# A change to a kernel

A Trainium2 kernel in raw Bass. Each change is traced through the code before it is run; then its result is given, and at the end why.

## The inputs

From the reference program:

~~~python
kernel_name = 'mk_prb_d1_jaxref_r8_591e25'
~~~

The reference program's inputs, by name, type and shape:

~~~text
L0_attn_x: float32 [8, 256, 128]
L0_attn_WQ: float32 [16, 8, 128]
L0_attn_WK: float32 [16, 8, 128]
L0_attn_WV: float32 [16, 8, 128]
L0_attn_WO: float32 [128, 128]
L0_attn_gamma: float32 [128]
L0_attn_beta: float32 [128]
L0_ffn_expert_tokens: float32 [8, 128]
L0_ffn_W1: float32 [8, 128, 512]
L0_ffn_b1: float32 [8, 512]
L0_ffn_W2: float32 [8, 512, 512]
L0_ffn_b2: float32 [8, 512]
L0_ffn_W3: float32 [8, 512, 128]
L0_ffn_b3: float32 [8, 128]
~~~

## The kernel

This version passes the check below. Parts that the changes do not touch are left out, as marked.

~~~python
import numpy as np
import concourse.bass as bass
from concourse import mybir
F32 = mybir.dt.float32
F32R = mybir.dt.float32r
BF16 = mybir.dt.bfloat16
I32 = mybir.dt.int32
U32 = mybir.dt.uint32
ALU = mybir.AluOpType
ACT = mybir.ActivationFunctionType
AX = mybir.AxisListType
NTOK, D, HID, NEXP = 2048, 128, 512, 8
NTT = NTOK // 128
# ... lines 14 to 20 stand in the diff
C_P, C_PM = 1668, 1669
# ... lines 22 to 28 stand in the diff
    c = np.zeros((128, C_N), np.float32)
    p = np.arange(128)
    c[:, C_ID:C_ID + 128] = np.eye(128)
    c[:, C_MASK:C_MASK + 128] = p[None, :] >= p[:, None]
    same = (p[:, None] // 8) == (p[None, :] // 8)
    c[:, C_BLK:C_BLK + 128] = same
    c[:, C_CEN:C_CEN + 128] = np.eye(128) - same / 8.0
    c[:, C_AVG:C_AVG + 128] = same / 8.0
    ex = np.arange(0, 8, 2, dtype=np.float32) / np.float32(8)
    angle = np.power(np.float32(10.0), np.float32(-4.0) * ex).astype(np.float32)
    pos = np.arange(SEQ, dtype=np.float32)
    ang = (pos[None, :] * angle[(p % 8) // 2][:, None]).astype(np.float32).astype(np.float64)
    sgn = np.where(p % 2 == 0, -1.0, 1.0)[:, None]
    g = (1.0 - 2.0 ** (-5.0 - (p // 8)))[:, None]
    up, down = g ** pos[None, :], g ** -pos[None, :].astype(np.float64)
    for n, t in enumerate((np.cos(ang) * up, np.sin(ang) * sgn * up, np.cos(ang) * down, np.sin(ang) * sgn * down)):
        c[:, C_TAB + 256 * n:C_TAB + 256 * (n + 1)] = t
    for m in range(4):
        c[:, C_HM + m] = ((p // 8) % 4) == m
    c[:, C_P] = p
    c[:, C_PM] = p % 32
    c[:, C_IT:C_IT + NTP] = np.arange(NTP)
# ... lines 51 to 56 stand in the diff
    b[:, B_ONE:B_ONE + 128] = 1
    b[:, B_LM:B_LM + 64] = (e[None, :] < e[:, None]).reshape(1, 64)
    return c, b
class Queue:
    def __init__(self, sem):
        self.sem, self.n, self.ops = sem, 0, []
    def __call__(self, fn, *needs, sig=True):
        self.ops.append((fn, [x for x in needs if x is not None], sig))
        if sig:
            self.n += 1
            return (self.sem, self.n)
    def dma(self, fn, done, *needs):
        self.ops.append((fn, [x for x in needs if x is not None], done.sem))
        done.n += 16
        return (done.sem, done.n)
    def emit(self, eng):
        seen = {}
        for fn, needs, sig in self.ops:
            for sem, value in needs:
                if seen.get(sem.name, 0) < value:
                    eng.wait_ge(sem, value)
                    seen[sem.name] = value
            ins = fn()
            if sig is True:
                ins.then_inc(self.sem, 1)
            elif sig is not False:
                ins.then_inc(sig, 16)
class DmaSem:
    def __init__(self, sem):
        self.sem, self.n = sem, 0
def moe_retention_kernel(nc, x, wqkv, wvo, gb, etokT, w1, w2, w3, bias, cf, cb, out):
    def at(name, cols, dt, off, parts=128):
        return nc.alloc_sbuf_tensor_at(name, [parts, cols], dt, offset=off)
    R0 = 16512
    W2H, W2L = R0, R0 + 65536
    W1H, W1L, W3O = R0 + 131072, R0 + 147456, R0 + 163840
    BO = R0 + 180224
    F0 = BO + 4608
    w2h = at("w2h", 8 * 2048, F32R, W2H)
    w2l = at("w2l", 8 * 2048, F32R, W2L)
    w1h = at("w1h", 8 * 512, F32R, W1H)
    w1l = at("w1l", 8 * 512, F32R, W1L)
    w3s = at("w3s", 8 * 512, F32, W3O)
    ball = at("ball", 1152, F32R, BO)
    o = F0
    ident = at("ident", 128, F32, o); o += 512
    gidx = at("gidx", NTP, U32, o); o += 160
    sidx = at("sidx", NTP, U32, o); o += 160
    ex = at("ex", NTP, F32, o); o += 160
    exi = at("exi", NTP, I32, o); o += 160
    pm = at("pm", 1, F32, o); o += 32
    stg = [at(f"stg{i}", 512, F32, o + 2048 * i) for i in range(4)]; o += 8192
    G0 = o
    xg = [at(f"xg{i}", 128, F32, (o if i < 2 else G0 - 4096 - 1024) + 512 * i) for i in range(4)]; o += 1024
    xh = [at(f"xh{i}", 128, F32R, o + 1024 * i) for i in range(2)]
    xl = [at(f"xl{i}", 128, F32R, o + 512 + 1024 * i) for i in range(2)]; o += 2048
    g1 = at("g1", 512, F32, o); o += 2048
    h1h = at("h1h", 512, F32R, o); o += 2048
    h1l = at("h1l", 512, F32R, o); o += 2048
    g2 = at("g2", 512, F32, o); o += 2048
    h2t = [at(f"h2t{i}", 512, F32, o + 2048 * i) for i in range(2)]; o += 4096
    ys = [at(f"ys{i}", 128, F32, o + 512 * i) for i in range(2)]; o += 1024
    sel = [at(f"sel{i}", 128, F32R, G0 - 8192 + 512 * i) for i in range(5)]
# ... lines 120 to 126 stand in the diff
    gbt = at("gbt", 2, F32, o); o += 32
    et = at("et", 8, F32, o); o += 32
    xr = at("xr", 256, F32, o); o += 1024
    vs = at("vs", 128, F32, o); o += 512
    rt = at("rt", 256, F32, o); o += 1024
# ... lines 132 to 158 stand in the diff
    dst = at("dst", 32, F32, o); o += 128
    dsi = at("dsi", 32, I32, o); o += 128
    dhi = at("dhi", 32, I32, o); o += 128
    dlo = at("dlo", 32, I32, o); o += 128
    dtf = at("dtf", 32, F32, o); o += 128
    dpf = at("dpf", 32, F32, o); o += 128
# ... lines 165 to 184 stand in the diff
    hm = lambda m: small[:, m:m + 1]
    pcol = small[:, C_P - C_HM:C_P - C_HM + 1]
    pmcol = small[:, C_PM - C_HM:C_PM - C_HM + 1]
    iot = small[:, C_IT - C_HM:C_IT - C_HM + NTP]
    k128 = small[:, C_K - C_HM:C_K - C_HM + 16]
    lm8 = small[:, C_L - C_HM:C_L - C_HM + 64]
    b_io, b_tri, b_one = (cbs[:, 128 * i:128 * i + 128] for i in range(3))
    b_lm = cbs[:, B_LM:B_LM + 64]
    S = lambda name: nc.alloc_semaphore(name)
    pe, act, dve, pool, sp = (Queue(S(f"q_{n}")) for n in ("pe", "act", "dve", "pool", "sp"))
    d_const, d_x, d_xn = DmaSem(S("d_const")), DmaSem(S("d_x")), DmaSem(S("d_xn"))
    d_bias, d_w3, d_base = DmaSem(S("d_bias")), DmaSem(S("d_w3")), DmaSem(S("d_base"))
    d_xr = DmaSem(S("d_xr"))
    d_stg = [DmaSem(S(f"d_stg{i}")) for i in range(4)]
    d_g = [DmaSem(S(f"d_g{i}")) for i in range(4)]
    d_s = DmaSem(S("d_s"))
    V, A, G, T = nc.vector, nc.scalar, nc.gpsimd, nc.tensor
    xt = x.rearrange("(t p) d -> p t d", p=128)
    xv = xn[:].rearrange("p (t d) -> p t d", d=128)
    d_x4 = [DmaSem(S(f"d_x{i}")) for i in range(4)]
# ... lines 205 to 220 stand in the diff
        for c in range(4):
            pieces.append((w2src[e, c], w2h[:, e * 2048 + c * 512:][:, 0:512], w2l[:, e * 2048 + c * 512:][:, 0:512]))
        pieces.append((w1[e], w1h[:, e * 512:(e + 1) * 512], w1l[:, e * 512:(e + 1) * 512]))
# ... lines 224 to 229 stand in the diff
        src, hi, lo = pieces[i]
# ... lines 231 to 237 stand in the diff
            last_lo[b] = pool(lambda: G.tensor_tensor(lo, stg[b][:], hi, ALU.subtract), h)
            w_done["p"] = last_lo[b]
    e_eps = dve(lambda: V.memset(eps[:], 1e-5))
    for t in range(16):
        e = dve(lambda t=t: V.bn_stats(st[:, 6 * t:6 * t + 6], xn[:, 128 * t:128 * t + 128]), e_x[t // 4])
    for t in range(16):
        e = dve(lambda t=t: V.bn_aggr(mv[:, 2 * t:2 * t + 2], st[:, 6 * t:6 * t + 6]), e)
    mvv = mv[:].rearrange("p (t k) -> p t k", k=2)
    e = act(lambda: A.activation(rstd[:], mvv[:, :, 1], ACT.Sqrt, bias=eps[:]), e)
    e = dve(lambda: V.reciprocal(rstd[:], rstd[:]), e)
    e_xn = []
    for t in range(16):
        e_xn.append(dve(lambda t=t: V.tensor_scalar(xn[:, 128 * t:128 * t + 128], xn[:, 128 * t:128 * t + 128],
# ... lines 251 to 266 stand in the diff
    state = {}
    r3 = lambda ap, a, b: ap.rearrange("p (a b) -> p a b", a=a, b=b)
    def dispatch():
        def step(fn, *needs):
            state["e"] = dve(fn, state.get("e"), *needs)
        scv = r3(sc[:], 16, 8)
        s_oth = scv.unsqueeze(2).to_broadcast([128, 16, 8, 8])
        s_own = scv.unsqueeze(3).to_broadcast([128, 16, 8, 8])
        four = lambda a: a.rearrange("p (t e f) -> p t e f", t=16, e=8)
        step(lambda: V.tensor_copy(sc[:], ps[5][:, 0:128]), e_sc, e_st)
        step(lambda: V.tensor_tensor(four(gt[:]), s_oth, s_own, ALU.is_gt))
        yield
        step(lambda: V.tensor_tensor(four(eq[:]), s_oth, s_own, ALU.is_equal))
        yield
        step(lambda: V.tensor_tensor(r3(eq[:], 16, 64), r3(eq[:], 16, 64),
                                     b_lm.unsqueeze(1).to_broadcast([128, 16, 64]), ALU.mult), e_cb)
# ... lines 283 to 288 stand in the diff
        pe(lambda: T.matmul(ps[5][:, 0:128], b_tri, msk[:], start=True, stop=False, skip_group_check=True), e_m, sig=False)
        for t in range(16):
            e_p = pe(lambda t=t: T.matmul(
                r3(ps[5][:, 8 * (t + 1):136], 16 - t, 8), b_one,
                mv3[:, t:t + 1, :].to_broadcast([128, 16 - t, 8]), start=False, stop=(t == 15), skip_group_check=True))
        yield
        step(lambda: V.tensor_copy(ne[:], ps[5][:, 128:136]), e_p)
        step(lambda: V.tensor_tensor(r3(cm[:], 8, 16), ne[:].unsqueeze(2).to_broadcast([128, 8, 16]),
                                     k128.unsqueeze(1).to_broadcast([128, 8, 16]), ALU.is_gt))
        step(lambda: V.tensor_reduce(ce[:], r3(cm[:], 8, 16), AX.X, ALU.add))
        step(lambda: V.tensor_tensor(r3(cm[:, 0:64], 8, 8), ce[:].unsqueeze(1).to_broadcast([128, 8, 8]),
                                     r3(lm8, 8, 8), ALU.mult))
        step(lambda: V.tensor_reduce(be[:], r3(cm[:, 0:64], 8, 8), AX.X, ALU.add))
        step(lambda: V.scalar_tensor_tensor(r3(s0[:], 16, 8), be[:].unsqueeze(1).to_broadcast([128, 16, 8]), 128.0,
                                            r3(ps[5][:, 0:128], 16, 8), ALU.mult, ALU.add))
        yield
        step(lambda: V.scalar_tensor_tensor(s1[:], s0[:], 1.0, msk[:], ALU.add, ALU.mult))
        step(lambda: V.tensor_reduce(dst[:, 0:16], r3(s1[:], 16, 8), AX.X, ALU.max))
        step(lambda: V.tensor_scalar(dst[:, 0:16], dst[:, 0:16], -1.0, None, ALU.add))
        step(lambda: V.scalar_tensor_tensor(s1[:], s0[:], -8192.0, msk[:], ALU.add, ALU.mult))
        step(lambda: V.tensor_reduce(dst[:, 16:32], r3(s1[:], 16, 8), AX.X, ALU.min))
        step(lambda: V.tensor_scalar(dst[:, 16:32], dst[:, 16:32], 8192.0, None, ALU.add))
        step(lambda: V.tensor_copy(dsi[:], dst[:]))
        step(lambda: V.tensor_scalar(dhi[:], dsi[:], 7, None, ALU.logical_shift_right))
        step(lambda: V.tensor_scalar(dlo[:], dsi[:], 127, None, ALU.bitwise_and))
        step(lambda: V.tensor_copy(dtf[:], dhi[:]))
        step(lambda: V.tensor_copy(dpf[:], dlo[:]))
        step(lambda: V.memset(ex[:], 0.0))
        for e_ in range(1, 8):
            step(lambda e_=e_: V.scalar_tensor_tensor(ex[:], iot, be[:, e_:e_ + 1], ex[:], ALU.is_ge, ALU.add))
# ... lines 319 to 327 stand in the diff
                                                      ALU.is_equal, ALU.mult))
            e = dve(lambda i=i, k=k: V.tensor_scalar(bt[k][:, NTP:2 * NTP], iot, dtf[:, i:i + 1], pcol,
# ... lines 330 to 339 stand in the diff
        step(lambda: V.tensor_scalar(tbe[:], tbh[:, 0:NTP], 0.0, 4096.0, ALU.is_equal, ALU.mult))
        step(lambda: V.tensor_tensor(tbe[:], tbe[:], tbg[:], ALU.add))
# ... lines 342 to 387 stand in the diff
                          R.get(("cross", b - 1)))
# ... lines 389 to 413 stand in the diff
        R["cen", b] = pe(lambda: mm(ps[7][:, 0:256], ccen, rt[:]), R["rt", b], R.get(("base", b - 1)))
        R["sq", b] = act(lambda: A.activation(sq[:], ps[7][:, 0:256], ACT.Square), R["cen", b], R.get(("var", b - 1)))
    def var(b):
        R["var", b] = pe(lambda: mm(ps[7][:, 256:512], cavg, sq[:]), R["sq", b])
        e = act(lambda: A.activation(rs[:], ps[7][:, 256:512], ACT.Sqrt, bias=eps[:]), R["var", b], R.get(("rn", b - 1)))
        e = dve(lambda: V.reciprocal(rs[:], rs[:]), e)
        e = dve(lambda: V.scalar_tensor_tensor(rn[:], ps[7][:, 0:256], gbt[:, 0:1], rs[:], ALU.mult, ALU.mult), e,
# ... lines 421 to 475 stand in the diff
    W = {}
    def gather(t):
        X["g", t] = pool.dma(lambda: nc.gpsimd.indirect_dma_start(
            xg[t % 4][:], None, xnd, bass.IndirectOffsetOnAxis(ap=gidx[:, t:t + 1], axis=0)),
            d_g[t % 4], X.get(("xT", t - 4)), state["e"], e_st, *attn_end, *(weights if t == 2 else []))
    def xtrans(t):
        X["xT", t] = pe(lambda: T.transpose(ps[5][:, 0:128], xg[t % 4][:], ident[:]), X["g", t], X.get(("xl", t - 1)))
        h = act(lambda: A.copy(xh[t % 2][:], ps[5][:, 0:128]), X["xT", t], X.get(("L1", t - 2)))
        X["xl", t] = dve(lambda: V.tensor_tensor(xl[t % 2][:], ps[5][:, 0:128], xh[t % 2][:], ALU.subtract), h)
        X["sel", t] = dve(lambda: V.tensor_scalar(sel[t % 5][0:64, :], ex[0:64, t:t + 1].to_broadcast([64, 128]),
                                                  pm[0:64, :], None, ALU.is_equal), X.get(("L3", t - 5)), *attn_end, *weights)
    def loadreg(t):
        regs[t] = nc.tensor.value_load(exi[0:1, t:t + 1], min_val=0, max_val=7)
    def layer1(t):
        bank = ps[0]
        n = t % 2
        def rhs(w):
            return w[:, bass.ds(regs[t] * 512, 512)]
        def first():
            if t < 2:
                loadreg(t)
            return mm(bank[:], sel[t % 5][0:64, :], ball[0:64, 0:512], True, False)
        pe(first, X["sel", t], X["xl", t], X.get(("g1", t - 1)), *weights, sig=False)
        pe(lambda: mm(bank[:], xh[n][:], rhs(w1l), False, False), sig=False)
        pe(lambda: mm(bank[:], xl[n][:], rhs(w1h), False, False), sig=False)
        X["L1", t] = pe(lambda: mm(bank[:], xh[n][:], rhs(w1h), False, True))
        X["g1", t] = act(lambda: A.activation(g1[:], bank[:], ACT.Gelu), X["L1", t], X.get(("T1", t - 1)))
    def trans1(t):
        for c in range(4):
            X["T1", t] = pe(lambda c=c: T.transpose(ps[1][:, 128 * c:128 * c + 128], g1[:, 128 * c:128 * c + 128],
                                                    ident[:]), X["g1", t], X.get(("h1l", t - 1)))
        h = act(lambda: A.copy(h1h[:], ps[1][:]), X["T1", t], X.get(("L2", t - 1)))
        X["h1l", t] = dve(lambda: V.tensor_tensor(h1l[:], ps[1][:], h1h[:], ALU.subtract), h, X.get(("L2", t - 1)))
    def layer2(t):
        bank = ps[2]
        n = t % 2
        def rhs(w, c):
            return w[:, bass.ds(regs[t] * 2048 + 512 * c, 512)]
        pe(lambda: mm(bank[:], sel[t % 5][0:64, :], ball[0:64, 512:1024], True, False), X.get(("g2", t - 1)), sig=False)
        for c in range(4):
            cc = slice(128 * c, 128 * c + 128)
            pe(lambda c=c, cc=cc: mm(bank[:], h1h[:, cc], rhs(w2l, c), False, False), X["h1l", t], sig=False)
            pe(lambda c=c, cc=cc: mm(bank[:], h1l[:, cc], rhs(w2h, c), False, False), sig=False)
            X["L2", t] = pe(lambda c=c, cc=cc: mm(bank[:], h1h[:, cc], rhs(w2h, c), False, c == 3))
            if c == 1 and t + 2 < NT:
                pe(lambda: loadreg(t + 2), sig=False)
        X["g2", t] = act(lambda: A.activation(g2[:], bank[:], ACT.Gelu), X["L2", t], X.get(("T2", t - 1)))
    def trans2(t):
        for c in range(4):
            X["T2", t] = pe(lambda c=c: T.transpose(ps[3][:, 128 * c:128 * c + 128], g2[:, 128 * c:128 * c + 128],
                                                    ident[:]), X["g2", t], X.get(("h2", t - 1)))
        X["h2", t] = dve(lambda: V.tensor_copy(h2t[t % 2][:], ps[3][:]), X["T2", t], X.get(("L3", t - 2)))
    def layer3(t):
        bank = ps[4][:, 0:128]
        n = t % 2
        def rhs(c):
            return w3s[:, bass.ds(regs[t] * 512 + 128 * c, 128)]
        pe(lambda: mm(bank, sel[t % 5][0:64, :], ball[0:64, 1024:1152], True, False), X.get(("ys", t - 1)), sig=False)
        for c in range(4):
            X["L3", t] = pe(lambda c=c: mm(bank, h2t[n][:, 128 * c:128 * c + 128], rhs(c), False, c == 3), X["h2", t])
        X["ys", t] = dve(lambda: V.tensor_scalar(ys[n][:], bank, 0.5, None, ALU.mult), X["L3", t], X.get(("add", t - 2)))
    def scatter(t):
        X["add", t] = pool.dma(lambda: nc.gpsimd.indirect_dma_start(
            out, bass.IndirectOffsetOnAxis(ap=sidx[:, t:t + 1], axis=0), ys[t % 2][:], None,
            bounds_check=NTOK - 1, oob_is_err=False, compute_op=ALU.add),
            d_s, X["ys", t], X.get(("add", t - 1)), *attn_end)
    gather(0)
    gather(1)
    xtrans(0)
    layer1(0)
    gather(2)
    gather(3)
    xtrans(1)
    trans1(0)
    layer1(1)
    xtrans(2)
    for t in range(NT):
        if t + 4 < NT:
            gather(t + 4)
        layer2(t)
# ... lines 556 to 567 left out
    pool.ops.append((lambda: None, [X["add", NT - 1]], False))
    with nc.Block() as block:
        @block.sync
        def _(eng):
            sp.emit(eng)
        @block.scalar
        def _(eng):
            act.emit(eng)
        @block.vector
        def _(eng):
            dve.emit(eng)
        @block.gpsimd
        def _(eng):
            pool.emit(eng)
        @block.tensor
        def _(eng):
            pe.emit(eng)
def kernel(**inputs):
# ... lines 586 to 589 left out
    wqT = a["L0_attn_WQ"].reshape(128, 128).T
    wkT = a["L0_attn_WK"].reshape(128, 128).T
    wvT = a["L0_attn_WV"].reshape(128, 128).T
    cf, cb = constants()
    arrays = {
# ... lines 595 to 597 left out
        "gb": np.stack([a["L0_attn_gamma"], a["L0_attn_beta"]], axis=1),
        "etokT": a["L0_ffn_expert_tokens"].T,
        "w1": a["L0_ffn_W1"], "w2": a["L0_ffn_W2"], "w3": a["L0_ffn_W3"],
        "bias": np.concatenate([a["L0_ffn_b1"], a["L0_ffn_b2"], a["L0_ffn_b3"]], axis=1),
        "cf": cf, "cb": cb,
# ... lines 603 to 611 left out
~~~

## The check

Each version is built for the chip and then run in the instruction-level simulator with its race detector on. The run must end, and the outputs must be finite and agree with the reference within bounds. A version can fail by a data race, a semaphore race, a deadlock, NaN or inf, wrong values, a read of memory that it has not written, or a refusal by the build. The simulator fills memory that was never written with NaN and refuses most reads of bytes that still belong to an earlier tile.

## Change 1, to the kernel above

~~~diff
--- before.py
+++ after.py
@@ -14,7 +14,7 @@
 NB, SEQ, NHEAD = 8, 256, 16
 NT = 39
 NTP = 40
-LATE = 2
+LATE = 3
 C_ID, C_MASK, C_BLK, C_CEN, C_AVG = 0, 128, 256, 384, 512
 C_TAB = 640
 C_HM = 1664
@@ -22,7 +22,8 @@
 C_IT = 1670
 C_K = 1710
 C_L = 1726
-C_N = 1790
+C_REP = 1790
+C_N = 2302
 B_IO, B_TRI, B_ONE, B_LM = 0, 128, 256, 384
 B_N = 448
 def constants():
@@ -51,6 +52,9 @@
     c[:, C_K:C_K + 16] = 128 * np.arange(16)
     e = np.arange(8)
     c[:, C_L:C_L + 64] = (e[None, :] < e[:, None]).reshape(1, 64)
+    m, part, u = p // 32, (p // 8) % 4, p % 8
+    for n, use in enumerate((part < 2, part >= 2, part % 2 == 0, part % 2 == 1)):
+        c[:, C_REP + 128 * n:C_REP + 128 * (n + 1)] = ((p[:, None] % 32) == (8 * m + u)[None, :]) & use[None, :]
     b = np.zeros((128, B_N), np.float32)
     b[:, B_IO:B_IO + 128] = p[None, :]
     b[:, B_TRI:B_TRI + 128] = p[:, None] < p[None, :]
@@ -120,7 +124,7 @@
     assert o <= 229368
     o = G0
     cs = at("cs", 512, F32, o); o += 2048
-    small = at("small", C_N - C_HM, F32, o); o += 512
+    small = at("small", C_REP - C_HM, F32, o); o += 512
     cbs = at("cbs", B_N, BF16, o); o += 896
     wq = at("wq", 512, F32, o); o += 2048
     wv = at("wv", 256, F32, o); o += 1024
@@ -132,27 +136,25 @@
     sq = at("sq", 256, F32, o); o += 1024
     rs = at("rs", 256, F32, o); o += 1024
     rn = at("rn", 256, F32, o); o += 1024
-    ob = [at(f"ob{i}", 256, F32, o + 1024 * i) for i in range(2)]; o += 2048
-    qr0 = at("qr0", 256, F32, o); o += 1024
-    kr0 = at("kr0", 256, F32, o); o += 1024
+    ob = [at(f"ob{i}", 256, F32, o) for i in range(1)] * 2; o += 1024
+    qr = [at("qr0", 256, F32, o), at("qr1", 256, F32, o + 1024)]; o += 2048
+    kr = [at("kr0", 256, F32, o), at("kr1", 256, F32, o + 1024)]; o += 2048
     st = at("st", 96, F32, o); o += 384
     mv = at("mv", 32, F32, o); o += 128
     rstd = at("rstd", 16, F32, o); o += 64
     eps = at("eps", 1, F32, o); o += 32
     assert o <= 229368, o
-    A0 = W2H + 49152
-    xn = at("xn", 2048, F32, A0)
-    xnt = at("xnt", 2048, F32, A0 + 8192)
+    A0 = W2H + 40960
+    B0 = W2L + 40960
+    C0, D0, E0 = W1H + 10240, W1L + 10240, W3O + 10240
     o = A0
-    gt = at("gt", 1024, BF16, o); o += 2048
-    eq = at("eq", 1024, BF16, o); o += 2048
-    oh = [at(f"oh{i}", 128, BF16, A0 + 256 * i) for i in range(8)]
-    bt = [at(f"bt{i}", 2 * NTP, BF16, A0 + 2048 + 160 * i) for i in range(8)]
-    sc = at("sc", 128, F32, o); o += 512
+    oh = [at(f"oh{i}", 128, BF16, o + 256 * i) for i in range(4)]; o += 1024
+    bt = [at(f"bt{i}", 2 * NTP, BF16, o + 160 * i) for i in range(4)]; o += 640
+    s1 = at("s1", 128, F32, A0)
+    cm = at("cm", 128, F32, A0 + 512)
+    sc = at("sc", 128, F32, A0 + 1024)
+    s0 = at("s0", 128, F32, o); o += 512
     msk = at("msk", 128, BF16, o); o += 256
-    s0 = at("s0", 128, F32, o); o += 512
-    s1 = at("s1", 128, F32, o); o += 512
-    cm = at("cm", 128, F32, o); o += 512
     ne = at("ne", 8, F32, o); o += 32
     ce = at("ce", 8, F32, o); o += 32
     be = at("be", 8, F32, o); o += 32
@@ -165,20 +167,27 @@
     tbh = at("tbh", 2 * NTP, F32, o); o += 320
     tbg = at("tbg", NTP, F32, o); o += 160
     tbe = at("tbe", NTP, F32, o); o += 160
-    assert o <= A0 + 8192
-    B0 = W2L + 49152
-    pt = [at(f"pt{i}", 512, F32, B0 + 2048 * i) for i in range(3)]
-    braw = at("braw", 1152, F32, B0)
-    btmp = at("btmp", 1152, F32R, B0 + 4608)
-    qx0 = at("qx0", 1024, F32, B0 + 6144)
-    tmp = at("tmp", 1024, F32, B0 + 10240)
-    kt = at("kt", 128, F32, B0 + 14336)
-    smt = at("smt", 128, F32, B0 + 14848)
-    kr1 = at("kr1", 256, F32, B0 + 15360)
-    vm = [at(f"vm{i}", 512, F32, W1H + 12288 + 2048 * i) for i in range(2)]
-    qx1 = at("qx1", 1024, F32, W1L + 12288)
-    tab = at("tab", 1024, F32, W3O + 12288)
-    qr, kr, qx = [qr0, qr0], [kr0, kr1], [qx0, qx1]
+    assert o <= A0 + 4096
+    xnt = at("xnt", 2048, F32, A0 + 4096)
+    pt = [at(f"pt{i}", 512, F32, A0 + 12288 + 2048 * i) for i in range(6)]
+    braw = at("braw", 1152, F32, A0 + 12288)
+    btmp = at("btmp", 1152, F32R, A0 + 12288 + 4608)
+    qx = at("qx", 4096, F32R, B0)
+    xn = at("xn", 2048, F32, B0)
+    kst = [at(f"kst{i}", 1024, F32R, B0 + 16384 + 4096 * i) for i in range(2)]
+    gt = at("gt", 1024, BF16, B0 + 20480)
+    eq = at("eq", 1024, BF16, B0 + 22528)
+    vm = [at(f"vm{i}", 640, F32, C0 + 2560 * i) for i in range(2)]
+    kt = at("kt", 128, F32, C0 + 5120)
+    smt = at("smt", 128, F32, C0 + 5632)
+    tab = at("tab", 1024, F32, D0)
+    qh = at("qh", 256, F32R, D0 + 4096)
+    ql = at("ql", 256, F32R, D0 + 5120)
+    tmp = at("tmp", 512, F32, E0)
+    repf = at("repf", 512, F32, A0 + 12288 + 10240)
+    repm = at("repm", 512, F32R, E0 + 2048)
+    kh = at("kh", 256, F32R, E0 + 4096)
+    kl = at("kl", 256, F32R, E0 + 5120)
     ps = [nc.alloc_psum_tensor(f"ps{i}", [128, 512], F32) for i in range(8)]
     xnd = nc.dram_tensor("xnd", (NTOK, D), F32, kind="Internal").ap()
     cmask, cblk, ccen, cavg = (cs[:, 128 * i:128 * i + 128] for i in range(4))
@@ -205,16 +214,18 @@
     e_x = []
     for i in range(4):
         e_x.append(sp.dma(lambda i=i: nc.sync.dma_start(xv[:, 4 * i:4 * i + 4, :], xt[:, 4 * i:4 * i + 4, :]), d_x4[i]))
-    for dst_, src_ in ((ident[:], cf[:, 0:128]), (cs[:], cf[:, 128:640]), (small[:], cf[:, C_HM:C_N]),
+    for dst_, src_ in ((ident[:], cf[:, 0:128]), (cs[:], cf[:, 128:640]), (small[:], cf[:, C_HM:C_REP]),
                        (tmp[:, 0:B_N], cb), (et[:], etokT), (wq[:], wqkv), (wv[:], wvo), (gbt[:], gb),
-                       (tab[:], cf[:, C_TAB:C_TAB + 1024])):
+                       (tab[:], cf[:, C_TAB:C_TAB + 1024]), (repf[:], cf[:, C_REP:C_N])):
         e_c = act.dma(lambda a=dst_, b=src_: nc.scalar.dma_start(a, b), d_const)
     e_z = dve(lambda: V.memset(braw[0:64, :], 0.0))
+    for c in range(2):
+        e_vz = pool(lambda c=c: G.memset(vm[c][:], 0.0))
     act.dma(lambda: nc.scalar.dma_start(braw[0:8, :], bias), d_bias, e_z)
     e_b = act.dma(lambda: nc.scalar.dma_start(braw[32:40, :], bias), d_bias, e_z)
     e_w3 = act.dma(lambda: nc.scalar.dma_start(
-        w3s[:].rearrange("p (e c k) -> p e c k", e=8, c=4)[:, 0:6].rearrange("p e c k -> p (e c) k"),
-        w3[0:6].rearrange("e (c p) k -> p (e c) k", p=128)), d_w3)
+        w3s[:].rearrange("p (e c k) -> p e c k", e=8, c=4)[:, 0:8 - LATE].rearrange("p e c k -> p (e c) k"),
+        w3[0:8 - LATE].rearrange("e (c p) k -> p (e c) k", p=128)), d_w3)
     w2src = w2.rearrange("e (c p) k -> e c p k", p=128)
     pieces = []
     for e in range(8):
@@ -224,6 +235,7 @@
     last_lo = [None] * 4
     staged = [0]
     w_done = {}
+    EARLY = 5 * (8 - LATE)
     def stage(after=()):
         i = staged[0]
         staged[0] += 1
@@ -231,7 +243,7 @@
         b = i % 4
         ld = sp.dma(lambda: nc.sync.dma_start(stg[b][:], src), d_stg[b], last_lo[b])
         h = act(lambda: A.copy(hi, stg[b][:]), ld, *after)
-        if i % 2 or i >= 30:
+        if i >= EARLY and i % 3:
             last_lo[b] = dve(lambda: V.tensor_tensor(lo, stg[b][:], hi, ALU.subtract), h)
             w_done["v"] = last_lo[b]
         else:
@@ -251,16 +263,18 @@
                                                   mv[:, 2 * t:2 * t + 1], rstd[:, t:t + 1], ALU.subtract, ALU.mult), e))
     dve(lambda: V.tensor_copy(pm[:], pmcol), e_c)
     e_cb = dve(lambda: V.tensor_copy(cbs[:], tmp[:, 0:B_N]), e_c)
+    e_rep = dve(lambda: V.tensor_copy(repm[:], repf[:]), e_c)
     e_st = sp.dma(lambda: nc.sync.dma_start(xnd.rearrange("(t p) d -> p t d", p=128), xv), d_xn, e_xn[15])
     e_xt = []
     for g in range(4):
         for t in range(4 * g, 4 * g + 4):
-            e = pe(lambda t=t, g=g: T.transpose(ps[g][:, 128 * (t % 4):128 * (t % 4) + 128],
+            e = e_tr = pe(lambda t=t, g=g: T.transpose(ps[g][:, 128 * (t % 4):128 * (t % 4) + 128],
                                                 xn[:, 128 * t:128 * t + 128], ident[:]), e_xn[t], e_c)
         e_xt.append(act(lambda g=g: A.copy(xnt[:, 512 * g:512 * g + 512], ps[g][:]), e))
         for t in range(4 * g, 4 * g + 4):
             e_sc = pe(lambda t=t: T.matmul(ps[5][:, 8 * t:8 * t + 8], xnt[:, 128 * t:128 * t + 128], et[:],
                                            start=True, stop=True), e_xt[g])
+    e_qz = pool(lambda: G.memset(qx[:].bitcast(F32), 0.0), e_st, e_tr)
     e = dve(lambda: V.tensor_copy(ball[0:64, :], braw[0:64, :]), e_b)
     e = dve(lambda: V.tensor_copy(btmp[32:64, :], braw[32:64, :]), e)
     e_ball = dve(lambda: V.tensor_tensor(ball[32:64, :], braw[32:64, :], btmp[32:64, :], ALU.subtract), e)
@@ -283,6 +297,7 @@
         step(lambda: V.tensor_tensor(gt[:], gt[:], eq[:], ALU.add))
         yield
         step(lambda: V.tensor_reduce(s0[:], r3(gt[:], 128, 8), AX.X, ALU.add))
+        R["gt"] = state["e"]
         step(lambda: V.tensor_scalar(msk[:], s0[:], 2.0, None, ALU.is_lt))
         e_m = state["e"]
         mv3 = r3(msk[:], 16, 8)
@@ -319,9 +334,9 @@
         step(lambda: V.tensor_copy(exi[:], ex[:]))
         yield
         e0 = state["e"]
-        used = [None] * 8
+        used = [None] * 4
         for i in range(32):
-            k = i % 8
+            k = i % 4
             t = i % 16
             dve(lambda i=i, k=k: V.tensor_scalar(oh[k][:], b_io, dpf[:, i:i + 1], None, ALU.is_equal), e0, used[k])
             dve(lambda i=i, k=k, t=t: V.tensor_scalar(bt[k][:, 0:NTP], iot, dtf[:, i:i + 1], float(t + 1),
@@ -330,10 +345,10 @@
                                                      ALU.is_equal, ALU.mult))
             used[k] = pe(lambda i=i, k=k: T.matmul(ps[5][:, 0:2 * NTP], oh[k][:], bt[k][:], start=(i == 0),
                                                    stop=(i == 31)), e)
-            if i % 8 == 7:
+            if i % 4 == 3:
                 yield
         state["e"] = e
-        step(lambda: V.tensor_copy(tbh[:], ps[5][:, 0:2 * NTP]), used[7])
+        step(lambda: V.tensor_copy(tbh[:], ps[5][:, 0:2 * NTP]), used[3])
         step(lambda: V.tensor_scalar(tbg[:], tbh[:, 0:NTP], -1.0, 0.0, ALU.add, ALU.max))
         step(lambda: V.scalar_tensor_tensor(tbg[:], tbg[:], 128.0, tbh[:, NTP:2 * NTP], ALU.mult, ALU.add))
         step(lambda: V.tensor_copy(gidx[:], tbg[:]))
@@ -342,46 +357,65 @@
         step(lambda: V.tensor_copy(sidx[:], tbe[:]))
         yield
     disp = dispatch()
-    for _ in range(4):
-        next(disp)
     ov = out.rearrange("(b c p) d -> b p c d", p=128, c=2)
     xrv = x.rearrange("(b c p) d -> b p c d", p=128, c=2)
-    for c in range(2):
-        e_vz = dve(lambda c=c: V.memset(vm[c][:], 0.0))
     mm = lambda o_, l, r, s=True, p=True: T.matmul(o_, l, r, start=s, stop=p, skip_group_check=True)
     R = {}
-    def proj(b):
+    d_ob = DmaSem(S("d_ob"))
+    tabv = {0: tab[:, 0:512], 1: tab[:, 512:1024]}
+    def proj(b, n):
         xs = xnt[:, 256 * b:256 * b + 256]
-        for n in range(4):
-            R["qk", n // 2, b] = pe(lambda n=n: mm(ps[n // 2][:, 256 * (n % 2):256 * (n % 2) + 256],
-                                                   wq[:, 128 * n:128 * n + 128], xs),
-                                    R.get(("rot", n // 2, b - 1)), e_xt[b // 2], e_c)
-        for n, dstb in ((0, qr[b % 2]), (1, kr[b % 2])):
-            half = tmp[:, 512 * n:512 * n + 512]
-            R["rot", n, b] = dve(lambda n=n, half=half: V.tensor_tensor(
-                half, ps[n][:], tab[:, 512 * n:512 * n + 512], ALU.mult), R["qk", n, b], e_cb)
-            R["qk_r", n, b] = dve(lambda half=half, dstb=dstb: V.tensor_tensor(
-                dstb[:], half[:, 0:256], half[:, 256:512], ALU.add), R["rot", n, b],
-                R.get(("cross", b - 1)), R.get(("sc", b - 1 if n == 0 else b - 2)))
-        for m in range(4):
-            R["qx", b] = act(lambda m=m: A.activation(qx[b % 2][:, 256 * m:256 * m + 256], qr[b % 2][:], ACT.Copy,
-                                                      scale=hm(m)), R["qk_r", 0, b], R.get(("sc", b - 2)), e_ball)
+        for k in range(2):
+            e = pe(lambda k=k: mm(ps[n][:, 256 * k:256 * k + 256], wq[:, 256 * n + 128 * k:256 * n + 128 * k + 128], xs),
+                   R.get(("qx", n, b - 1)), e_xt[b // 2], e_c)
+        dstb = (qr, kr)[n][b % 2]
+        hi, lo = ((qh, ql), (kh, kl))[n]
+        e = dve(lambda: V.tensor_tensor(tmp[:], ps[n][:], tabv[n], ALU.mult), e, e_cb, R.get("tmp"))
+        R["tmp"] = R["rot", n, b] = dve(lambda: V.tensor_tensor(dstb[:], tmp[:, 0:256], tmp[:, 256:512], ALU.add), e,
+                                        R.get(("cross", b - 2)), R.get(("kt", b - 2)))
+        e = act(lambda: A.copy(hi[:], dstb[:]), R["tmp"], R.get(("rep", n, b - 1)))
+        R["lo", n, b] = dve(lambda: V.tensor_tensor(lo[:], dstb[:], hi[:], ALU.subtract), e, R.get(("rep", n, b - 1)))
+    def stack(b, n):
+        hi, lo = ((qh, ql), (kh, kl))[n]
+        for g in range(4):
+            rows, cols = slice(32 * g, 32 * g + 32), slice(256 * (g // 2), 256 * (g // 2) + 256)
+            for k, (src, s_) in enumerate(((hi, True), (lo, False))):
+                w = repm[rows, 256 * n + 128 * k:256 * n + 128 * k + 128]
+                R["rep", n, b] = pe(lambda g=g, src=src, s_=s_, w=w, rows=rows, cols=cols: mm(
+                    ps[g % 2][:, cols], w, src[rows, :], s_, not s_), R["lo", n, b],
+                    R["repg", n, g - 2, b] if g > 1 else None, R["rot", 0, b], R["rot", 1, b],
+                    R.get(("stk", 1, b)) if n == 0 else None, R.get(("stkv", b)) if n == 0 else None, e_rep)
+            R["repg", n, g, b] = R["rep", n, b]
+    def unstack_k(b):
+        for i in range(2):
+            R["stk", 1, b] = act(lambda i=i: A.copy(
+                kst[b % 2][:].rearrange("p (j i c) -> p j i c", j=2, i=2)[:, :, i, :], r3(ps[i][:], 2, 256)),
+                                 R["repg", 1, 2 + i, b], R.get(("sc", b - 2)), R.get("gt"))
+    def unstack_q(b):
+        qv = qx[:].rearrange("p (j i m c) -> p j i m c", j=2, i=2, m=4)
+        for i, eng, copy in ((0, act, A.copy), (1, dve, V.tensor_copy)):
+            for m in range(4):
+                rows = slice(32 * m, 32 * m + 32)
+                e = eng(lambda i=i, m=m, rows=rows, copy=copy: copy(
+                    qv[rows, :, i, m, :], r3(ps[i][rows, :], 2, 256)),
+                    R["repg", 0, 2 + i, b], R.get(("sc", b - 1)), e_qz)
+            R["qx", i, b] = e
+        R["stk", 0, b] = R["qx", 0, b]
+        R["stkd", b] = R["qx", 1, b]
     def projv(b):
         for c in range(2):
-            R["v", b] = pe(lambda c=c: mm(ps[2][:, 128 * c:128 * c + 128],
-                                          xnt[:, 256 * b + 128 * c:256 * b + 128 * c + 128], wv[:, 0:128]),
-                           R.get(("smt", b - 1)), R.get(("vcopy", b - 1)))
+            e = pe(lambda c=c: mm(ps[2][:, 128 * c:128 * c + 128],
+                                  xnt[:, 256 * b + 128 * c:256 * b + 128 * c + 128], wv[:, 0:128]),
+                   R.get(("smt", b - 1)))
         for c in range(2):
-            dv = vm[c][:].rearrange("p (g q) -> p g q", g=4)
-            for m in range(4):
-                R["vm", b] = dve(lambda c=c, m=m, dv=dv: V.tensor_copy(
-                    dv[:, :, 40 * m:40 * m + 8],
-                    ps[2][:, 128 * c:128 * c + 128].rearrange("p (g q) -> p g q", g=4)[:, :, 8 * m:8 * m + 8]),
-                    R["v", b], R.get(("av", b - 1)), e_vz)
-        R["vcopy", b] = dve(lambda: V.tensor_copy(vs[:], ps[2][:, 0:128]), R["v", b], R.get(("s", b - 1)))
+            R["vm", b] = act(lambda c=c: A.copy(
+                vm[c][:].rearrange("p (g m u) -> p g m u", g=4, m=4)[:, :, :, 0:8],
+                ps[2][:, 128 * c:128 * c + 128].rearrange("p (g m u) -> p g m u", g=4, m=4)),
+                e, R.get(("av", b - 1)), e_vz)
+        R["vs", b] = act(lambda: A.copy(vs[:], ps[2][:, 0:128]), e, R.get(("s", b - 1)))
     def ktrans(b):
-        e = pe(lambda: T.transpose(ps[2][:, 256:384], kr[b % 2][:, 0:128], ident[:]), R["qk_r", 1, b], R["vcopy", b])
-        R["kt", b] = dve(lambda: V.tensor_copy(kt[:], ps[2][:, 256:384]), e, R.get(("s", b - 1)))
+        e = pe(lambda: T.transpose(ps[2][:, 256:384], kr[b % 2][:, 0:128], ident[:]), R["rot", 1, b], R["vs", b])
+        R["kt", b] = act(lambda: A.copy(kt[:], ps[2][:, 256:384]), e, R.get(("s", b - 1)))
     def smat(b):
         R["s", b] = pe(lambda: mm(ps[2][:, 384:512], kt[:], vs[:]), R["kt", b])
         R["smt", b] = dve(lambda: V.tensor_tensor(smt[:], ps[2][:, 384:512], cblk, ALU.mult), R["s", b],
@@ -389,25 +423,32 @@
     def score(b, i):
         c, g = divmod(i, 4)
         n = 8 * b + i
-        bank, rows = 3 + n % 2, slice(32 * g, 32 * g + 32)
-        R["sc", b] = pe(lambda: mm(r3(ps[bank][:], 4, 128), kr[b % 2][rows, 128 * c:128 * c + 128],
-                                   r3(qx[b % 2][rows, :], 4, 256)[:, :, 128 * c:128 * c + 128]),
-                        R["qx", b], R["qk_r", 1, b], R.get(("p", n - 2)))
-        R["p", n] = dve(lambda: V.tensor_tensor(r3(pt[n % 3][:], 4, 128), r3(ps[bank][:], 4, 128),
-                                                cmask.unsqueeze(1).to_broadcast([128, 4, 128]), ALU.mult),
-                        R["sc", b], R.get(("avn", n - 3)), e_ball)
+        bank, p = 3 + n % 2, pt[n % 6]
+        qv = qx[:].rearrange("p (g m c i) -> p g m c i", g=4, m=4, c=2)
+        R["sc", b] = pe(lambda: mm(r3(ps[bank][:], 4, 128), kst[b % 2][:, 256 * g + 128 * c:256 * g + 128 * c + 128],
+                                   qv[:, g, :, c, :]),
+                        R["qx", g % 2, b], R["stk", 1, b], R.get(("evac", n - 2)))
+        if g == 3:
+            e = R["evac", n] = act(lambda: A.copy(p[:], ps[bank][:]), R["sc", b], R.get(("avn", n - 6)), e_ball)
+            R["p", n] = pool(lambda: G.affine_select(out=r3(p[:], 4, 128), in_=r3(p[:], 4, 128),
+                                                     compare_op=ALU.is_ge, fill=0.0, base=0,
+                                                     pattern=[[0, 4], [1, 128]], channel_multiplier=-1), e)
+        else:
+            R["p", n] = R["evac", n] = dve(lambda: V.tensor_tensor(
+                r3(p[:], 4, 128), r3(ps[bank][:], 4, 128), cmask.unsqueeze(1).to_broadcast([128, 4, 128]), ALU.mult),
+                R["sc", b], R.get(("avn", n - 6)), e_ball, e_rep)
     def cross(b):
         R["cross", b] = pe(lambda: mm(ps[6][:, 128:256], smt[:], qr[b % 2][:, 128:256], True, False), R["smt", b],
                            R.get(("rt", b - 1)))
-    def av(b, i):
-        c, g = divmod(i, 4)
-        n = 8 * b + i
+    def av(b, c):
         for m in range(4):
-            e = pe(lambda m=m: mm(ps[6][32 * g:32 * g + 32, 128 * c:128 * c + 128],
-                                  vm[c][:, 128 * g + 32 * m:128 * g + 32 * m + 32],
-                                  pt[n % 3][:, 128 * m:128 * m + 128], c == 0 and m == 0, m == 3),
-                   R["p", n], R["vm", b], R.get(("rt", b - 1)))
-        R["avn", n] = R["av", b] = e
+            for g in range(4):
+                n = 8 * b + 4 * c + g
+                e = pe(lambda m=m, g=g, n=n: mm(ps[6][32 * g:32 * g + 32, 128 * c:128 * c + 128],
+                                                vm[c][:, 160 * g + 32 * m:160 * g + 32 * m + 32],
+                                                pt[n % 6][:, 128 * m:128 * m + 128], c == 0 and m == 0, m == 3),
+                       R["p", n], R["vm", b], R.get(("rt", b - 1)))
+                R["avn", n] = R["av", b] = e
     def evac(b):
         R["rt", b] = act(lambda: A.copy(rt[:], ps[6][:, 0:256]), R["av", b], R.get(("cen", b - 1)))
     def centre(b):
@@ -421,55 +462,78 @@
                 R.get(("y", b - 1)))
         R["rn", b] = dve(lambda: V.tensor_scalar(rn[:], rn[:], gbt[:, 1:2], None, ALU.add), e)
     def wout(b):
-        ld = act.dma(lambda: nc.scalar.dma_start(xr[:].rearrange("p (c d) -> p c d", c=2), xrv[b]), d_xr, R.get(("base", b - 1)))
+        ld = sp.dma(lambda: nc.sync.dma_start(xr[:].rearrange("p (c d) -> p c d", c=2), xrv[b]), d_xr, R.get(("base", b - 1)))
         for c in range(2):
             R["y", b] = pe(lambda c=c: mm(ps[7][:, 256 + 128 * c:384 + 128 * c], rn[:, 128 * c:128 * c + 128],
                                           wv[:, 128:256]), R["rn", b])
-        R["base", b] = dve(lambda: V.tensor_tensor(ob[b % 2][:], ps[7][:, 256:512], xr[:], ALU.add), R["y", b], ld,
-                           R.get(("ost", b - 2)))
-        R["ost", b] = act.dma(lambda: nc.scalar.dma_start(ov[b], ob[b % 2][:].rearrange("p (c d) -> p c d", c=2)),
-                              d_ob[b % 2], R["base", b])
-    d_ob = [DmaSem(S(f"d_ob{i}")) for i in range(2)]
-    proj(0)
+        R["base", b] = dve(lambda: V.tensor_tensor(ob[0][:], ps[7][:, 256:512], xr[:], ALU.add), R["y", b], ld,
+                           R.get(("ost", b - 1)))
+        R["ost", b] = act.dma(lambda: nc.scalar.dma_start(ov[b], ob[0][:].rearrange("p (c d) -> p c d", c=2)),
+                              d_ob, R["base", b])
+    proj(0, 1)
+    proj(0, 0)
+    stack(0, 1)
+    unstack_k(0)
+    stack(0, 0)
+    unstack_q(0)
     projv(0)
     for b in range(NB):
-        for i in range(8):
-            score(b, i)
-            if i == 0:
-                ktrans(b)
-            if i == 1 and b:
-                centre(b - 1)
-            if i == 2:
-                smat(b)
-            if i >= 2:
-                av(b, i - 2)
-            if i == 3 and b:
-                var(b - 1)
-            if i == 4 and b:
-                wout(b - 1)
-            if i == 5:
-                cross(b)
-            if i in (1, 3, 5, 6) and staged[0] < 30:
+        more = b + 1 < NB
+        score(b, 0)
+        score(b, 1)
+        if more:
+            proj(b + 1, 1)
+        score(b, 2)
+        if b:
+            centre(b - 1)
+        ktrans(b)
+        score(b, 3)
+        if more:
+            proj(b + 1, 0)
+        smat(b)
+        if b:
+            var(b - 1)
+        if staged[0] < EARLY:
+            stage()
+        score(b, 4)
+        av(b, 0)
+        score(b, 5)
+        if more:
+            stack(b + 1, 1)
+            unstack_k(b + 1)
+        if staged[0] < EARLY:
+            stage()
+        score(b, 6)
+        cross(b)
+        if b:
+            wout(b - 1)
+        score(b, 7)
+        if more:
+            stack(b + 1, 0)
+            unstack_q(b + 1)
+        av(b, 1)
+        evac(b)
+        if more:
+            projv(b + 1)
+        for _ in range(2):
+            if staged[0] < EARLY:
                 stage()
-        if b + 1 < NB:
-            proj(b + 1)
-        av(b, 6)
-        av(b, 7)
-        evac(b)
-        if b + 1 < NB:
-            projv(b + 1)
         next(disp, None)
+        next(disp, None)
+        if b == 0:
+            next(disp, None)
+            next(disp, None)
     centre(NB - 1)
     var(NB - 1)
     wout(NB - 1)
     for _ in disp:
         pass
-    attn_end = [R["y", NB - 1], R["base", NB - 1], R["rn", NB - 1], R["ost", NB - 1], R["ost", NB - 2], state["e"]]
+    attn_end = [R["y", NB - 1], R["base", NB - 1], R["rn", NB - 1], R["ost", NB - 1], R["p", 8 * NB - 1], state["e"]]
     while staged[0] < 40:
         stage(after=attn_end)
     e_w3b = act.dma(lambda: nc.scalar.dma_start(
-        w3s[:].rearrange("p (e c k) -> p e c k", e=8, c=4)[:, 6:8].rearrange("p e c k -> p (e c) k"),
-        w3[6:8].rearrange("e (c p) k -> p (e c) k", p=128)), d_w3, *attn_end)
+        w3s[:].rearrange("p (e c k) -> p e c k", e=8, c=4)[:, 8 - LATE:8].rearrange("p e c k -> p (e c) k"),
+        w3[8 - LATE:8].rearrange("e (c p) k -> p (e c) k", p=128)), d_w3, *attn_end)
     weights = [w_done["v"], w_done["p"], e_w3, e_w3b]
     X = {}
     regs = {}
~~~

### Trace

1. The hunks, in order.
   - Constants: LATE becomes 3, with a new C_REP block of four 128-column 0/1 matrices.
   - Layout: `small` ends at C_REP. ob becomes one buffer; qr becomes a pair. A0, B0, C0, D0, E0 start after five experts, and everything temporary there is re-placed, with new qx, kst, qh, ql, kh, kl, repf, repm and six pt.
   - Loads: a repf DMA, vm memsets on gpsimd, w3 split at expert 5.
   - stage(): EARLY = 25 and a new engine split.
   - Prologue: repm copy, `e_tr`, `e_qz` memset of qx.
   - dispatch: `R["gt"]`, rings of 4. The four `next(disp)` before the attention code are removed.
   - Attention: proj split by n, stack, unstack_k and unstack_q new, score at full K, affine_select on gpsimd, av by half.
   - Main loop reordered, dispatch now advanced at the end of each batch; attn_end and the late weights adjusted.

2. Sizes. W2H = 16512, W2L = 82048, so A0 = 57472 and 24576 bytes remain before W2L. xnt takes A0+4096 to +12288 and six pt take +12288 to +24576, which fits exactly. B0 = 123008: qx takes 16384 and two kst take 8192, 24576 in all, ending at W1H = 147584. C0 has 6144 bytes: vm 5120, kt 512, smt 512. D0 holds tab 4096, qh 1024, ql 1024. E0 holds tmp 2048, repm 2048, kh and kl 2048. All fit.

3. Do early weights land on temporaries? `if staged[0] < EARLY` admits 25 pieces, five per expert, so experts 0 to 4, which end at 40960 in w2 and 10240 in w1. w3 loads `0:8 - LATE`, also five. Four stage calls per batch reach 25 in the seventh batch. Closed.

4. pt shares bytes with braw (pt0 to pt2), btmp (pt2 to pt4) and repf (pt5). The first pt writes wait on `e_ball`, and the vector ones also on `e_rep`. pt[5] is first written at n = 5 (g = 1, vector), so repf has been read. At n = 11 the scalar write waits on avn 5, which follows p 5. Closed by those waits.

5. xn lies on qx[0:2048]. `e_qz = pool(..., e_st, e_tr)` waits for the store to xnd and the last transpose; the statistics and normalisation precede those. unstack_q waits on e_qz. Nothing printed reads xn afterwards. Closed.

6. Banks 0 and 1. stack writes both after `R["rot", 0, b], R["rot", 1, b]`. stack(b, 0) also waits on `("stk", 1, b)`, the scalar copy of the K stack. The next proj into bank n waits on `("qx", n, b - 1)`. Within a bank, g = 2 opens its group with start only after `R["repg", n, g - 2, b]`; the Trainium skill's PSUM page says such a start clears bits, not data, and the g = 0 group is already finished. Closed.

7. New operands. affine_select runs on gpsimd over pt, which is SBUF, after the scalar evacuation of PSUM, so the PSUM ban on that engine is respected. stack matmuls take both operands from the same 32 rows. vm's zero columns come from the gpsimd memset through `e_vz`. No illegality appears.

8. gt and eq. `gt` is at B0 + 20480 for 2048 bytes and `eq` at B0 + 22528 for 2048. `kst[1]` starts at B0 + 16384 + 4096 = B0 + 20480 and is 4096 bytes. So gt is kst[1] columns 0:512 and eq is columns 512:1024. What keeps them apart? The guard is `R.get("gt")` in unstack_k, with `R["gt"] = state["e"]` set inside the generator just after the reduce that last reads gt.

9. When is that key set? The reduce sits after the third printed yield, so the fourth `next(disp, None)` reaches it. Those calls stand at the end of iteration b = 0 (two, plus two under `if b == 0`). In the same iteration, earlier, stands `stack(b + 1, 1)` then `unstack_k(b + 1)`, which is unstack_k(1) into kst[1]. Needs are evaluated when the op is appended, so `R.get("gt")` is None there. The prologue's unstack_k(0) also gets None, but writes kst[0], harmlessly. From b = 1 on the key exists, but unstack_k(2) writes kst[0]; the next kst[1] write is unstack_k(3).

10. Is the dispatch then ordered after the last read of kst[1] for batch 1? Its steps wait on `state.get("e")`, `e_sc, e_st` and `e_cb`; none is a score. On the vector queue the gt write follows the batch-0 work, including unstack_q(1), which waits on stack(1, 0), which waits on `("stk", 1, 1)`. So the write of gt comes after the scalar copy has filled kst[1], and destroys K for batch 1.

11. The reader is score(1, 0), n = 8: `kst[b % 2][:, 256 * g + 128 * c:...]`, columns 0:128 of kst[1]. It waits on `("qx", 0, 1)` (scalar), `("stk", 1, 1)` (scalar) and `("evac", 6)` (vector, queued before the dispatch steps). PE's queue before it holds av(0, 1) and projv(1), whose waits are on pt, vm and smt of batch 0, all ahead of the dispatch steps as well. No wait reaches the gt step, and the gt step waits on nothing from score(1, 0). A vector write and a tensor read of the same SBUF bytes are unordered either way. The Trainium skill's overview says engines run in parallel and synchronise only through semaphores, and calls unsynced access to the same memory a real hazard.

12. Could the ordering arise later? score(1, 2) waits on evac 8, a vector op queued after the dispatch steps, so it is ordered but reads 0/1 bf16 pairs in place of K. score(1, 0) and score(1, 1) stay unordered with the gt write. The old code ran its first four dispatch steps before any attention op, and that loop is what the change removed.

13. Remaining places, briefly. sc, s1 and cm overlay oh and bt, but they are dead before the one-hot loop, on the vector chain. ob as one buffer waits on `("ost", b - 1)`. tmp is protected by `e_cb` and `R.get("tmp")`. kt and vs wait on `("s", b - 1)`. None adds a fault.

14. Weighing. One fault is firm: gt and eq are written over kst[1] while batch 1 scores need it. No schedule supplies the missing order, and the detector should meet the vector write against the tensor read before any output is compared. Wrong scores for batch 1 would follow, but rank second. The forecast is a data race.

Verdict before the run: it fails with a data race (chance of passing: 4 in 100).

### Result

The version read memory that it had not written, or went out of bounds.

~~~text
RuntimeError: Attempt to read data for sbuf tensor kst1_145 (id: 102) accessed memory that's potentially conflicting with
  - gt_146 (line 93, 
~~~

## Trying a fix

Steps 8 to 11 found it: `kst1_145` in the message is `kst[1]`, and `gt_146` is the `gt` laid over its columns 0:512. The number 93 belongs to the entry for `gt_146`, where the message is cut. Repair must append the `gt`/`eq` steps before `unstack_k(1)`.

~~~diff
--- before.py
+++ after.py
@@ -362,4 +362,6 @@
     mm = lambda o_, l, r, s=True, p=True: T.matmul(o_, l, r, start=s, stop=p, skip_group_check=True)
     R = {}
+    for _ in range(4):
+        next(disp)
     d_ob = DmaSem(S("d_ob"))
     tabv = {0: tab[:, 0:512], 1: tab[:, 512:1024]}
@@ -521,7 +523,4 @@
         next(disp, None)
         next(disp, None)
-        if b == 0:
-            next(disp, None)
-            next(disp, None)
     centre(NB - 1)
     var(NB - 1)
~~~

Four advances after `R = {}` append every use of `gt` and `eq` before attention and set `R["gt"]`, so `unstack_k(1)` waits for the last read before it fills `kst[1]`. Placing them above `R = {}` would raise a NameError. Bank 5 and the small dispatch tiles are not used by attention, and every need is still appended earlier, so no deadlock follows. The main risk is a fault in the new stacks or overlays that the early stop hid. Chance of passing: 84 in 100.

The patched version passed the check.

The run confirms that the patch cures the fault; it was not run on a chip. The cause credits "Steps 8 to 11", but step 11's missing order is false. "Repair must append" is too strong, since bytes for `gt` and `eq` that no live tile needs would also do, if the layout has them. Four `next` calls again stand before the attention code, as in the kernel before the change; the later ones stay in the batch loop. The second hunk, untested alone, is not proven needed. `R["gt"]` in place of `R.get("gt")` would expose a missing key at build time.

## Why change 1 failed

The rule is that a need protects only if its key is set when the op is queued. Here the copy into `kst[1]` comes first, the comparison steps overwrite it, and the score reads bytes that now belong to another tile.

That order is fixed by semaphores. The vector part of `unstack_q(1)` follows `("stk", 1, 1)` and precedes the gt steps on the vector queue. The fourth `next` also queues on PE, ahead of score n = 8, the `b_tri` matmul that waits on `e_m`, and `e_m` follows the reduce.

In the kernel before the change, four `next(disp)` stood before all attention work, and `kr` did not share bytes with `gt` or `eq`. A chip would be harmed: by the code, batch 1 would multiply by comparison flags in place of K (not run).

The trace in hindsight. Steps 8 to 10 found the overlay, the empty guard and the late write correctly. Step 11 went wrong: "PE's queue before it holds av(0, 1) and projv(1)" was taken as the whole list, and "No wait reaches the gt step" followed from it. The end-of-batch `next` calls also queue PE work: the fourth brings the `b_tri` matmul with the need `e_m`, and `emit` puts that wait into the PE stream before score n = 8. So the write of `gt` and its last read both precede that score.

Step 12's claim that `score(1, 0)` and `score(1, 1)` stay unordered is false for the same reason, as is step 14's "No schedule supplies the missing order". No race remains, because the overwrite is ordered between fill and read. Step 14's "the detector should meet the vector write against the tensor read" and its forecast of a data race were therefore wrong about the kind of failure. The printed dispatch body showed this. The trace named no second fault, and the patched version's pass shows none in the check.

To carry over. When a generator's steps are moved past the code that looks up its key, check whether that key is already set when the lookup is queued. Before calling an overwrite a race, list everything the `next` calls put on the reader's queue ahead of the read, since a wait there may order it into a plain read of the wrong tensor's bytes.
